# A change to a kernel

A Trainium2 kernel in raw Bass. Each change is traced through the code before it is run; then its result is given, and at the end why.

## The inputs

From the reference program:

~~~python
kernel_name = 'mk_recurrent_d2_jaxref_r8_50f9f7'
~~~

The reference program's inputs, by name, type and shape:

~~~text
L0_attn_x: float32 [8, 256, 256]
L0_attn_W_qkv: float32 [256, 768]
L0_attn_W_o: float32 [256, 256]
L0_ffn_W1: float32 [1024, 256]
L0_ffn_W2: float32 [256, 1024]
L0_ffn_W3: float32 [1024, 256]
L1_attn_wq: float32 [2048, 256]
L1_attn_wk: float32 [2048, 256]
L1_attn_wv: float32 [2048, 256]
L1_attn_wo: float32 [256, 2048]
L1_attn_q_norm_w: float32 [128]
L1_attn_k_norm_w: float32 [128]
L1_attn_rope_cos: float32 [256, 64]
L1_attn_rope_sin: float32 [256, 64]
L1_ffn_gate_w: float32 [16, 256]
L1_ffn_gate_b: float32 [16]
L1_ffn_w1_shared: float32 [256, 176]
L1_ffn_w2_shared: float32 [176, 256]
L1_ffn_w3_shared: float32 [256, 176]
L1_ffn_w1_routed: float32 [16, 256, 176]
L1_ffn_w2_routed: float32 [16, 176, 256]
L1_ffn_w3_routed: float32 [16, 256, 176]
~~~

## The kernel

This version passes the check below. Parts that the changes do not touch are left out, as marked.

~~~python
import concourse.bass as bass
from concourse import mybir
from contextlib import ExitStack
F32 = mybir.dt.float32
F32R = mybir.dt.float32r
BF16 = mybir.dt.bfloat16
ALU = mybir.AluOpType
ACT = mybir.ActivationFunctionType
AX = mybir.AxisListType
P = 128
NB, T, D = 8, 256, 256
TT, KD = T // P, D // P
NT = NB * TT
H0, E0 = 16, 16
GH = 4
NG = H0 // GH
GR = GH * E0
KR = GR + 2
FF = 1024
NJ = FF // P
# ... lines 21 to 23 left out
NE, TOPK, HE = 16, 4, 176
# ... lines 25 to 28 left out
def build(nc, x, pack_qk, pack_vo, pack_w1, pack_w3, pack_w2, pack_attn, pack_moe, gate_b, q_norm, k_norm,
          rope_cosT, rope_sinT, ident_c, hadamard_c, tri_add_c, tri_mul_c, alibi_q_c, alibi_k_c, head_mask_c, before_c, out):
    ctx = ExitStack()
    with ctx:
        def sem(name):
            return ctx.enter_context(nc.semaphore(name))
# ... lines 35 to 39 left out
        xs_all = sb("x_all", [P, NT, D])
        probT = sb("probT", [P, NB * T], F32R)
        ident = sb("ident", [P, P])
        raw = sb("raw", [P, 2, 2048])
        qk_scale = sb("qk_scale", [P, H1])
        tri_mul = sb("tri_mul", [P, P])
        half_pow = sb("half_pow", [P, 8])
        a_stack = ExitStack()
        def sa(name, shape, dt=F32):
            return sb(name, shape, dt, a_stack)
        wqk_h, wqk_l = sa("wqk_h", [P, KD, NG * P], F32R), sa("wqk_l", [P, KD, NG * P], F32R)
        w1_h, w1_l = sa("w1_h", [P, KD, FF], F32R), sa("w1_l", [P, KD, FF], F32R)
# ... lines 52 to 67 stand in the diff
        pex = sa("pex", [P, 3, GH, P])
        pT0 = sa("pT0", [P, 3, GH, P])
        rden0 = sa("rden0", [P, NG, TT, GH])
        y0 = sa("y0", [P, TT, D])
        th0, hid = sa("th0", [P, 2, T]), sa("hid", [P, 2, T])
        hid_h, hid_l = sa("hid_h", [P, 4, T], F32R), sa("hid_l", [P, 4, T], F32R)
        wvo_h, wvo_l = sa("wvo_h", [P, 1280], F32R), sa("wvo_l", [P, 1280], F32R)
        gate_bias, before = sa("gate_bias", [P, NE]), sa("before", [P, NE, NE])
        st1, mv1, ve1, rs1 = sa("st1", [P, TT, 6]), sa("mv1", [P, TT, 2]), sa("ve1", [P, TT]), sa("rs1", [P, TT])
        waited = sa("waited", [P, 1])
        xn1 = sa("xn1", [P, TT, D])
        yT0h, yT0l = sa("yT0h", [P, KD, T], F32R), sa("yT0l", [P, KD, T], F32R)
        s0 = sa("s0", [P, TT, D])
        gate0 = sa("gate0", [P, TT, D])
        xT1h_c, xT1l_c = sa("xT1h_c", [P, KD, T], F32R), sa("xT1l_c", [P, KD, T], F32R)
        lgT = sa("lgT", [P, T])
        r_th, r_sc = sa("r_th", [P, TT, NE]), sa("r_sc", [P, TT, NE])
        r_gt, r_ge = sa("r_gt", [P, TT, NE, NE]), sa("r_ge", [P, TT, NE, NE])
        r_rank, r_w = sa("r_rank", [P, TT, NE]), sa("r_w", [P, TT, NE])
        r_sum, r_p = sa("r_sum", [P, TT]), sa("r_p", [P, TT, NE])
        r_split = sa("r_split", [P, TT, P], F32R)
# ... lines 89 to 115 left out
        x0_loaded, x_loaded, consts_loaded = sem("x0_loaded"), sem("x_loaded"), sem("consts_loaded")
        ident_loaded, w2_loaded = sem("ident_loaded"), sem("w2_loaded")
        raw_loaded = [sem("raw_loaded0"), sem("raw_loaded1")]
        out_stored = sem("out_stored")
        consts_made, rope_made, pow_made = sem("consts_made"), sem("rope_made"), sem("pow_made")
        wa_hi, wa_lo = sem("wa_hi"), sem("wa_lo")
        fw_step, fw_hi, fw_lo, fw_done, w2_hi, w2_lo = (sem(n) for n in (
            "fw_step", "fw_hi", "fw_lo", "fw_done", "w2_hi", "w2_lo"))
        xT0_ps, qk0_ps, v0_ps, s0_ps, pT0_ps, y0_ps, yT0_ps, o0_ps, up_ps, down_ps = (sem(n) for n in (
            "xT0_ps", "qk0_ps", "v0_ps", "s0_ps", "pT0_ps", "y0_ps", "yT0_ps", "o0_ps", "up_ps", "down_ps"))
        xT1_ps, lgT_ps, lg_ps, probT_ps = (sem(n) for n in ("xT1_ps", "lgT_ps", "lg_ps", "probT_ps"))
        xT0h_sb, v0_sb, exp0, pT0_sb, yT0h_sb, s0_sb, th0_sb, hidh_sb = (sem(n) for n in (
# ... lines 128 to 135 stand in the diff
        xT0l_sb, xT1l_sb, max0, z0_sb, hid_sb, hidl_sb = (sem(n) for n in (
            "xT0l_sb", "xT1l_sb", "max0", "z0_sb", "hid_sb", "hidl_sb"))
        rden0_sb, y0_sb, yT0l_sb, gf_sb, sgf_sb, x1_sb, route, split_sb = (sem(n) for n in (
            "rden0_sb", "y0_sb", "yT0l_sb", "gf_sb", "sgf_sb", "x1_sb", "route", "split_sb"))
        split_hi = sem("split_hi")
        qk1_ps, v1_ps, qT1_ps, kT1_ps, s1_ps, y1_ps, yT1_ps, o1_ps = (sem(n) for n in (
            "qk1_ps", "v1_ps", "qT1_ps", "kT1_ps", "s1_ps", "y1_ps", "yT1_ps", "o1_ps"))
        xs_sb, sq_sb, v1_sb, qT1_sb, tanh1, exp1, yT1h_sb, bw_hi = (sem(n) for n in (
            "xs_sb", "sq_sb", "v1_sb", "qT1_sb", "tanh1", "exp1", "yT1h_sb", "bw_hi"))
        ssq_sb, msq_sb, rstd_sb, qn_sb, masked1 = (sem(n) for n in ("ssq_sb", "msq_sb", "rstd_sb", "qn_sb", "masked1"))
        kT1_sb, rden1_sb, y1_sb, yT1l_sb, acc1, bw_lo, v1_ones = (sem(n) for n in (
            "kT1_sb", "rden1_sb", "y1_sb", "yT1l_sb", "acc1", "bw_lo", "v1_ones"))
        up1_ps, gate_ps, prob_ps, down1_ps, gT_ps = (sem(n) for n in ("up1_ps", "gate_ps", "prob_ps", "down1_ps", "gT_ps"))
        h3_sb, u_sb, th1_sb, wu_sb, z1_sb, z1h_sb, z1l_sb, acc_sb = (sem(n) for n in (
            "h3_sb", "u_sb", "th1_sb", "wu_sb", "z1_sb", "z1h_sb", "z1l_sb", "acc_sb"))
        cw_hi, cw_lo, rows_made, tho_sb, go_sb, so_sb, o_sb_made = (sem(n) for n in (
            "cw_hi", "cw_lo", "rows_made", "tho_sb", "go_sb", "so_sb", "o_sb_made"))
        N_CONST = 12
        def after(eng, s, value):
            if isinstance(value, int) and value <= 0:
                return
            eng.wait_ge(s, value)
        A_LOADS, C_PAIRS = 4, NC // 2
        def raw_ready(eng, n):
# ... lines 160 to 166 stand in the diff
        def _(sp):
            sp.dma_start(xs_all[:, 0:TT, :], x[0].rearrange("(t p) d -> p t d", p=P)).then_inc(x0_loaded, 16)
            sp.dma_start(ident[:], ident_c).then_inc(ident_loaded, 16)
            sp.dma_start(raw[:, 0, 0:KD * NG * P], pack_qk).then_inc(raw_loaded[0], 16)
            for dst, src in ((head_mask, head_mask_c), (tri_add32, tri_add_c),
                             (hadamard, hadamard_c), (tri_mul, tri_mul_c), (before, before_c)):
                sp.dma_start(dst[:], src).then_inc(consts_loaded, 16)
            sp.dma_start(alibi_q, alibi_q_c).then_inc(consts_loaded, 16)
            sp.dma_start(alibi_k, alibi_k_c).then_inc(consts_loaded, 16)
            sp.dma_start(gate_bias[:], gate_b.partition_broadcast(P)).then_inc(consts_loaded, 16)
            sp.dma_start(norm_w[:, 0:1], q_norm).then_inc(consts_loaded, 16)
            sp.dma_start(norm_w[:, 1:2], k_norm).then_inc(consts_loaded, 16)
# ... lines 179 to 198 left out
            def store_norm(b):
                sp.wait_ge(xT1l_sb, b + 1)
                for s, part in enumerate((xT1h_c, xT1l_c)):
                    sp.dma_start(xT1_dram[s, bass.ds(b, 1)].rearrange("a p n -> p (a n)"),
                                 part[:].bitcast(F32).rearrange("p k t -> p (k t)")).then_inc(xT1_stored, 16)
            def load_norm(b):
                sp.wait_ge(xT1_stored, 32 * (b + 1) if b == NB - 1 else 32 * (NB - 1))
                for s, part in enumerate((xT1h, xT1l)):
                    sp.dma_start(part[:, :, b * T:(b + 1) * T].bitcast(F32),
# ... lines 208 to 242 left out
        def _(pe):
# ... lines 244 to 251 left out
                o = banks[0][:, :].rearrange("p (k t) -> p k t", k=KD)
                for t in range(TT):
                    for k in range(KD):
                        last = pe.transpose(o[:, k, t * P:(t + 1) * P], xn0[:, t, k * P:(k + 1) * P], ident[:])
                last.then_inc(xT0_ps, 1)
            def up(b, j):
                n = UP_BANK[j]
                o = banks[n][:, :].rearrange("p (g t) -> p g t", g=2)
                for g, (wh, wl) in enumerate(((w1_h, w1_l), (w3_h, w3_l))):
                    for k in range(KD):
                        last = three(o[:, g, :], wh[:, k, j * P:(j + 1) * P], wl[:, k, j * P:(j + 1) * P],
# ... lines 263 to 268 stand in the diff
                for i, (qt, kt) in enumerate(((0, 0), (1, 0), (1, 1))):
                    o, c = trio[:, i, :], slice(qt * P, (qt + 1) * P)
                    q = [v[0:KR, g, c] for v in (qT0h, qT0l)]
                    k = [v[0:KR, g % 2, :, kt * P:(kt + 1) * P] for v in (kz0h, kz0l)]
                    if qt == kt:
                        pe.matmul(o, ident_b[:], tri_add[:].rearrange("p h k -> p (h k)"), start=True, stop=False)
                    o = o.rearrange("p (h k) -> p h k", h=GH)
                    pe.matmul(o, q[0], k[0], start=qt != kt, stop=False)
                    pe.matmul(o, q[0], k[1], start=False, stop=False)
                    last = pe.matmul(o, q[1], k[0], start=False, stop=True)
                last.then_inc(s0_ps, 1)
            def probs_T(b, g, blocks):
                pe.wait_ge(exp0, 4 * b + g + 1)
                for i in blocks:
                    n = 3 * g + i
                    after(pe, pT0_sb, 12 * b + n - 1)
                    o = more[:, n % 2, :].rearrange("p (h q) -> p h q", h=GH)
                    for h in range(GH):
                        last = pe.transpose(o[:, h, :], pex[:, i, h, :], ident[:])
                    last.then_inc(pT0_ps, 1)
            def mix(b, g):
# ... lines 290 to 293 left out
                o = banks[n][:, 0:TT * GH * (E0 + 1)].rearrange("p (t h e) -> p t h e", t=TT, h=GH)
                for h in range(GH):
                    hh = g * GH + h
# ... lines 297 to 300 left out
            def down(b, j):
                pe.wait_ge(hidl_sb, 8 * b + j + 1)
                o = more[:, 2, :].rearrange("p (t d) -> p t d", t=TT)
                for t in range(TT):
                    c = slice(t * P, (t + 1) * P)
# ... lines 306 to 308 left out
                    last = pe.matmul(o[:, t, :], hid_h[:, j % 4, c], w2_l[:, j, :], start=False, stop=j == NJ - 1,
                                     skip_group_check=True)
                last.then_inc(down_ps, 1)
            def norm_T1(b, n=0):
                pe.wait_ge(xn1_sb, 2 * b + 2)
                o = banks[n][:, :].rearrange("p (k t) -> p k t", k=KD)
                for t in range(TT):
                    for k in range(KD):
                        last = pe.transpose(o[:, k, t * P:(t + 1) * P], xn1[:, t, k * P:(k + 1) * P], ident[:])
                last.then_inc(xT1_ps, 1)
# ... lines 319 to 335 left out
            def out_T(b):
                pe.wait_ge(y0_sb, 4 * b + 4)
                o = banks[0][:, :].rearrange("p (k t) -> p k t", k=KD)
                for tt in range(TT):
                    for k in range(KD):
                        last = pe.transpose(o[:, k, tt * P:(tt + 1) * P], y0[:, tt, k * P:(k + 1) * P], ident[:])
                last.then_inc(yT0_ps, 1)
            def project_out(b):
# ... lines 344 to 346 left out
                for tt in range(TT):
                    for k in range(KD):
                        c = slice(tt * P, (tt + 1) * P)
# ... lines 350 to 353 left out
            def queries_keys(b, pair):
                o = banks[1][:, :].rearrange("p (g t) -> p g t", g=2)
                for n in range(2):
                    c = slice((2 * pair + n) * P, (2 * pair + n + 1) * P)
# ... lines 358 to 361 left out
            def values(b):
                o = banks[0][:, :].rearrange("p (t d) -> p t d", t=TT)
                wv = [w[:, 0:512].rearrange("p (k d) -> p k d", k=KD) for w in (wvo_h, wvo_l)]
                for tt in range(TT):
                    for k in range(KD):
                        c = slice(tt * P, (tt + 1) * P)
# ... lines 368 to 371 left out
            def batch(b, first, final):
# ... lines 373 to 379 left out
                pe.wait_ge(qT0l_sb, 2 * b + 1)
# ... lines 381 to 385 left out
                if first:
                    pe.wait_ge(consts_made, 1)
                    pe.wait_ge(alibi_lo, 2)
# ... lines 389 to 391 left out
                pe.wait_ge(qT0l_sb, 2 * b + 2)
# ... lines 393 to 402 left out
                if not first:
                    norm_T1(t)
                if first:
                    pe.wait_ge(fw_lo, 1)
                    pe.wait_ge(hid_sb, 4)
                    for i in range(4):
                        if i >= 2:
                            pe.wait_ge(w2_lo, i - 1)
                        c = slice(2 * i, 2 * i + 2)
                        o = banks[i % 2][:, :].rearrange("p (j d) -> p j d", j=2)
                        pe.matmul(o, hadamard_r[:], w2_h[:, c, :], start=True, stop=False)
                        pe.matmul(o, hadamard_r[:], w2_l[:, c, :], start=False, stop=True).then_inc(fw_done, 1)
# ... lines 415 to 474 left out
            def project_qk(n, i, tt):
                b, par = i % NB, (i // NB) % 2
                w = [v[:, par, 0:1024].rearrange("p (k c) -> p k c", k=KD) for v in (bw_h, bw_l)]
                c = slice(b * T + tt * P, b * T + (tt + 1) * P)
# ... lines 479 to 483 left out
            def project_v(n, i):
# ... lines 485 to 487 left out
                for tt in range(TT):
                    c = slice(b * T + tt * P, b * T + (tt + 1) * P)
# ... lines 490 to 538 left out
            def project_o(n, i):
# ... lines 540 to 543 left out
                for tt in range(TT):
                    c = slice(tt * P, (tt + 1) * P)
# ... lines 546 to 550 left out
            def unit_pair(w, first):
                for i in range(2 * NB):
# ... lines 553 to 581 left out
                    if first and i == 0:
                        norm_T1(t, 1)
# ... lines 584 to 617 left out
            def hidden_up(m, i):
                par, blk, c, r = (i // 8) % 2, (i % 8) // 2, i % 2, i % 2
                cols = slice(blk * BLK, (blk + 1) * BLK)
                for s, o, read, done in ((0, b1[r], u_sb, up1_ps), (1, b3[r], h3_sb, gate_ps)):
# ... lines 622 to 627 left out
                    last.then_inc(done, 1)
# ... lines 629 to 633 left out
            def hidden_down(m, i):
# ... lines 635 to 639 left out
                for k in range(KD):
                    d = slice(k * P, (k + 1) * P)
# ... lines 642 to 670 left out
                o = banks[n % 2][:, :].rearrange("p (t d) -> p t d", t=TT)
                for t in range(TT):
                    c = (n % 2) * T + t * P
                    for k in range(KD):
                        last = pe.transpose(o[:, t, k * P:(k + 1) * P], g_o[:, k, c:c + P], ident[:])
                last.then_inc(gT_ps, 1)
        @block.scalar
        def _(act):
            raw_ready(act, 0)
            act.activation(wqk_h[:].rearrange("p k c -> p (k c)"), raw[:, 0, 0:KD * NG * P], ACT.Copy).then_inc(wa_hi, 1)
            def norm_T0(b):
                act.wait_ge(xT0_ps, b + 1)
# ... lines 683 to 699 stand in the diff
                    for h in range(GH):
                        c = slice(h * P, (h + 1) * P)
                        if t == 0:
                            o, i = pex[:, 0, h, :], trio[:, 0, c]
                        else:
                            o, i = pex[:, 1:3, h, :], trio[:, 1:3, c]
                        last = act.activation(o, i, ACT.Exp, bias=nmax[:, g, t, h:h + 1])
                last.then_inc(exp0, 1)
            def probs_T(b, g, blocks):
                after(act, y0_ps, 4 * b + g)
                for i in blocks:
                    n = 3 * g + i
                    act.wait_ge(pT0_ps, 12 * b + n + 1)
                    act.activation(pT0[:, i, :, :].rearrange("p h q -> p (h q)"), more[:, n % 2, :], ACT.Copy)\
# ... lines 714 to 719 left out
            def hidden_hi(b, j):
                act.wait_ge(hid_sb, 8 * b + j + 1)
                after(act, down_ps, 8 * b + j - 3)
                act.activation(hid_h[:, j % 4, :], hid[:, j % 2, :], ACT.Copy).then_inc(hidh_sb, 1)
# ... lines 724 to 728 left out
            def norm_T1(b, n=0):
                act.wait_ge(xT1_ps, b + 1)
                after(act, xT1_stored, 32 * b)
                after(act, lgT_ps, b)
                act.activation(xT1h_c[:].rearrange("p k t -> p (k t)"), banks[n][:, :], ACT.Copy).then_inc(xT1h_sb, 1)
            def logits_T(b, n=0):
                act.wait_ge(lgT_ps, b + 1)
                act.activation(lgT[:], banks[n][:, 0:T], ACT.Copy).then_inc(lgT_sb, 1)
# ... lines 737 to 740 left out
            def route_T(b, n=0):
                act.wait_ge(probT_ps, b + 1)
                act.activation(probT[:, bass.ds(b * T, T)], banks[n][:, 0:T], ACT.Copy).then_inc(probT_sb, 1)
            def project_out(b):
                act.wait_ge(o0_ps, b + 1)
                after(act, x1_sb, b)
                act.activation(s0[:].rearrange("p t d -> p (t d)"), banks[0][:, :], ACT.Copy).then_inc(s0_sb, 1)
            def ffn_hi(n, w):
                raw_ready(act, n)
                act.activation(w[:].rearrange("p k c -> p (k c)"), raw[:, n % 2, :], ACT.Copy).then_inc(wa_hi, 1)
            def batch(b, first, final):
                t = b - 1
                if not first:
                    gate_out(t)
# ... lines 755 to 765 stand in the diff
                               ACT.Copy).then_inc(v0_sb, 1)
                if first:
                    ffn_hi(3, w3_h)
                gate_tanh(b, 0)
# ... lines 770 to 789 stand in the diff
                        act.wait_ge(fw_done, i + 1)
                        act.activation(w2_h[:, 2 * i:2 * i + 2, :].rearrange("p j d -> p (j d)"), banks[i % 2][:, :],
                                       ACT.Copy, scale=0.5 * float(FF) ** -0.5).then_inc(w2_hi, 1)
                gate_tanh(b, 4)
                if not first:
                    logits_T(t)
                hidden_hi(b, 4)
                probs_T(b, 1, (0, 1))
                gate_tanh(b, 5)
                probs_T(b, 1, (2,))
                exps(b, 2)
# ... lines 801 to 817 left out
                act.activation(yT0h[:].rearrange("p k t -> p (k t)"), banks[0][:, :], ACT.Copy).then_inc(yT0h_sb, 1)
            norm_T0(0)
            act.wait_ge(consts_loaded, 16 * N_CONST)
            act.activation(qT0h[GR:KR, :, :].rearrange("p g t -> p (g t)"), alibi_q, ACT.Copy)\
               .then_inc(alibi_hi, 1)
            act.activation(kz0h[GR:KR, :, :, :].rearrange("p g h t -> p (g h t)"),
                           alibi_k, ACT.Copy).then_inc(alibi_hi, 1)
            raw_ready(act, 1)
            act.activation(wvo_h[:], raw[:, 1, 0:1280], ACT.Copy).then_inc(wa_hi, 1)
# ... lines 827 to 832 left out
            def unit_hi(v, par, q):
# ... lines 834 to 837 left out
                c = slice(512 * q, 512 * q + 512)
                act.activation(bw_h[:, par, c], raw[:, raw_half, c], ACT.Copy).then_inc(bw_hi, 1)
# ... lines 840 to 849 left out
            def step(n, i, first, last_unit, next_unit):
                def live(lag):
                    return not first or i >= lag
                for tt in range(TT):
# ... lines 854 to 856 left out
                    act.activation(xs[:, i % 2, tt, :, :, :].rearrange("p s h e -> p (s h e)"), banks[tt][:, :],
                                   ACT.Copy).then_inc(xs_sb, 1)
# ... lines 859 to 863 left out
                act.activation(v1[:, i % 4, :, :, 0:E1], banks[0][:, :].rearrange("p (t h e) -> p t h e", t=TT, h=2),
                               ACT.Copy).then_inc(v1_sb, 1)
                if first and i == 0:
                    norm_T1(t, 1)
# ... lines 868 to 880 left out
            def key_query(n, i):
                act.wait_ge(qT1_ps, n + 1)
                act.activation(qT1[:, i % 2, :, :].rearrange("p h t -> p (h t)"), trio[:, 2, :], ACT.Copy)\
# ... lines 884 to 888 left out
            def out_hi(n, i):
                act.wait_ge(yT1_ps, n + 1)
                after(act, o1_ps, n - 1)
                act.activation(yT1h[:, i % 2, :, :].rearrange("p h t -> p (h t)"), trio[:, 2, :], ACT.Copy)\
# ... lines 893 to 909 left out
            def pair_hi(p, par, q):
# ... lines 911 to 914 left out
                c = slice(512 * q, 512 * q + 512)
                act.activation(cw_h[:, par, c], raw[:, raw_half, c], ACT.Copy).then_inc(cw_hi, 1)
            def pair_rows(p, par):
                act.activation(rows_cur[:, par, :, :].rearrange("p c h -> p (c h)"),
                               raw[:, (A_LOADS + NU + par) % 2, 1536:1536 + 2 * P], ACT.Copy).then_inc(rows_made, 1)
            def expert_step(m, i, shared):
# ... lines 921 to 923 left out
                act.activation(h3[:, r, :], trio[:, r, :], ACT.Copy).then_inc(h3_sb, 1)
# ... lines 925 to 932 left out
                act.activation(z1h[:, r, :], z1[:, r, :], ACT.Copy).then_inc(z1h_sb, 1)
# ... lines 934 to 954 left out
        def _(dve):
# ... lines 956 to 959 left out
            def f32(ap):
                return ap.bitcast(F32)
            def lo(out, full, hi):
                return dve.tensor_tensor(out=out, in0=full, in1=f32(hi), op=ALU.subtract)
# ... lines 964 to 982 left out
            def normalise(b, xn, mv, rs, rs_sem, xn_sem):
                dve.wait_ge(rs_sem, b + 1)
                for t in range(TT):
                    dve.tensor_scalar(out=xn[:, t, :], in0=tile(b, t), scalar1=mv[:, t, 0:1], scalar2=rs[:, t:t + 1],
                                      op0=ALU.subtract, op1=ALU.mult).then_inc(xn_sem, 1)
            stats(0, st0, mv0, ve0, st0_sb, mv0_sb, ve0_sb)
            normalise(0, xn0, mv0, rs0, rs0_sb, xn0_sb)
            raw_ready(dve, 0)
            dve.wait_ge(wa_hi, 1)
            lo(wqk_l[:].rearrange("p k c -> p (k c)"), raw[:, 0, 0:KD * NG * P], wqk_h[:].rearrange("p k c -> p (k c)"))\
                .then_inc(wa_lo, 1)
            def norm_T0(b):
# ... lines 995 to 1009 stand in the diff
                   qT0h[0:GR, 2 * pair:2 * pair + 2, :].rearrange("p g t -> p (g t)")).then_inc(qT0l_sb, 1)
            def maxima(b, g):
                dve.wait_ge(s0_ps, 4 * b + g + 1)
                dve.tensor_reduce(out=nmax[:, g, 0, :], in_=trio[:, 0, :].rearrange("p (h k) -> p h k", h=GH),
                                  axis=AX.X, op=ALU.max, negate=True).then_inc(max0, 1)
                dve.tensor_reduce(out=nmax[:, g, 1, :], in_=trio[:, 1:3, :].rearrange("p c (h k) -> p h c k", h=GH),
                                  axis=AX.XY, op=ALU.max, negate=True).then_inc(max0, 1)
            def hidden(b, j):
                n = UP_BANK[j]
                r = j % 2
                dve.wait_ge(th0_sb, 8 * b + j + 1)
                dve.scalar_tensor_tensor(out=th0[:, r, :], in0=th0[:, r, :], scalar=1.0, in1=banks[n][:, 0:T],
                                         op0=ALU.add, op1=ALU.mult).then_inc(z0_sb, 1)
                dve.wait_ge(z0_sb, 8 * b + j + 1)
                after(dve, hidl_sb, 8 * b + j - 1)
                dve.tensor_tensor(out=hid[:, r, :], in0=banks[n][:, T:2 * T], in1=th0[:, r, :], op=ALU.mult)\
                   .then_inc(hid_sb, 1)
            def heads_out(b, g):
                n = MIX_BANK[g]
                dve.wait_ge(y0_ps, 4 * b + g + 1)
                o = banks[n][:, 0:TT * GH * (E0 + 1)].rearrange("p (t h e) -> p t h e", t=TT, h=GH)
                dve.reciprocal(out=rden0[:, g, :, :], in_=o[:, :, :, E0]).then_inc(rden0_sb, 1)
                dve.wait_ge(rden0_sb, 4 * b + g + 1)
                y = y0[:, :, g * GH * E0:(g + 1) * GH * E0].rearrange("p t (h e) -> p t h e", h=GH)
                dve.tensor_tensor(out=y, in0=o[:, :, :, 0:E0],
                                  in1=rden0[:, g, :, :].unsqueeze(3).to_broadcast([P, TT, GH, E0]), op=ALU.mult)\
                   .then_inc(y0_sb, 1)
            def gate_out(b):
                dve.wait_ge(thf_sb, b + 1)
                flat = gate0[:].rearrange("p t d -> p (t d)")
                dve.scalar_tensor_tensor(out=flat, in0=flat, scalar=1.0, in1=more[:, 2, :], op0=ALU.add, op1=ALU.mult)\
                   .then_inc(gf_sb, 1)
            def gate_s(b):
                dve.wait_ge(gf_sb, b + 1)
                dve.wait_ge(s0_sb, b + 1)
                dve.tensor_tensor(out=gate0[:], in0=gate0[:], in1=s0[:], op=ALU.mult).then_inc(sgf_sb, 1)
            def residual(b):
                dve.wait_ge(sgf_sb, b + 1)
                dve.scalar_tensor_tensor(out=seq(b), in0=gate0[:], scalar=0.5, in1=seq(b), op0=ALU.mult, op1=ALU.add)\
                   .then_inc(x1_sb, 1)
            def norm_T1(b, n=0):
                dve.wait_ge(xT1h_sb, b + 1)
                lo(xT1l_c[:].rearrange("p k t -> p (k t)"), banks[n][:, :], xT1h_c[:].rearrange("p k t -> p (k t)"))\
                    .then_inc(xT1l_sb, 1)
            def router(b):
# ... lines 1055 to 1061 left out
                link(dve.scalar_tensor_tensor(out=r_sc[:], in0=r_th[:], scalar=0.5,
                                              in1=gate_bias[:].unsqueeze(1).to_broadcast([P, TT, NE]),
                                              op0=ALU.mult, op1=ALU.add))
                other, own = r_sc[:].unsqueeze(2).to_broadcast(four), r_sc[:].unsqueeze(3).to_broadcast(four)
                link(dve.tensor_tensor(out=r_ge[:], in0=other, in1=own, op=ALU.is_ge))
                link(dve.tensor_tensor(out=r_ge[:], in0=r_ge[:], in1=before[:].unsqueeze(1).to_broadcast(four),
                                       op=ALU.mult))
# ... lines 1069 to 1071 left out
                link(dve.scalar_tensor_tensor(out=r_w[:], in0=r_rank[:], scalar=float(TOPK), in1=r_sc[:],
                                              op0=ALU.is_lt, op1=ALU.mult))
                link(dve.tensor_reduce(out=r_sum[:], in_=r_w[:], axis=AX.X, op=ALU.add))
                link(dve.reciprocal(out=r_sum[:], in_=r_sum[:]))
                link(dve.tensor_tensor(out=r_p[:], in0=r_w[:], in1=r_sum[:].unsqueeze(2).to_broadcast([P, TT, NE]),
                                       op=ALU.mult))
# ... lines 1078 to 1080 left out
                lo(r_split[:, :, NE:2 * NE], r_p[:], r_split[:, :, 0:NE]).then_inc(split_sb, 1)
            def butterfly(k):
# ... lines 1083 to 1089 left out
                dve.tensor_tensor(out=o[:, :, k % 2, :], in0=i[:, :, 0, :], in1=i[:, :, 1, :],
                                  op=(ALU.add, ALU.subtract)[k % 2]).then_inc(fw_step, 1)
            def hadamard_lo():
                dve.wait_ge(fw_hi, 1)
                lo(w2_l[:].rearrange("p j d -> p (j d)"), raw[:, 1, :], w2_h[:].rearrange("p j d -> p (j d)"))\
                    .then_inc(fw_lo, 1)
                for i in range(4):
                    dve.wait_ge(w2_hi, i + 1)
                    c = slice(2 * i, 2 * i + 2)
                    dve.scalar_tensor_tensor(out=w2_l[:, c, :].rearrange("p j d -> p (j d)"), in0=banks[i % 2][:, :],
                                             scalar=0.5 * float(FF) ** -0.5,
                                             in1=f32(w2_h[:, c, :]).rearrange("p j d -> p (j d)"),
                                             op0=ALU.mult, op1=ALU.subtract).then_inc(w2_lo, 1)
            def batch(b, first, final):
                t = b - 1
                def beside(*steps):
                    for k in steps if first else ():
                        butterfly(k)
                def ffn_lo(n, wl, wh):
                    dve.wait_ge(wa_hi, n + 1)
# ... lines 1110 to 1123 stand in the diff
                if not first:
                    gate_s(t)
                beside(0)
                hidden(b, 0)
                if not first:
# ... lines 1129 to 1135 stand in the diff
                hidden(b, 2)
                beside(3, 4)
                if not first:
                    normalise(t, xn1, mv1, rs1, rs1_sb, xn1_sb)
                maxima(b, 1)
                beside(5)
# ... lines 1142 to 1148 stand in the diff
                hidden(b, 4)
                maxima(b, 2)
                if not final:
                    stats(b + 1, st0, mv0, ve0, st0_sb, mv0_sb, ve0_sb)
                hidden(b, 5)
                heads_out(b, 1)
                if not first:
                    router(t)
                maxima(b, 3)
                hidden(b, 6)
                heads_out(b, 2)
                if not final:
# ... lines 1161 to 1166 left out
                lo(yT0l[:].rearrange("p k t -> p (k t)"), banks[0][:, :], yT0h[:].rearrange("p k t -> p (k t)"))\
# ... lines 1168 to 1171 left out
            lo(wvo_l[:], raw[:, 1, 0:1280], wvo_h[:]).then_inc(wa_lo, 1)
            dve.wait_ge(alibi_hi, 2)
            lo(qT0l[GR:KR, :, :].rearrange("p g t -> p (g t)"), alibi_q,
               qT0h[GR:KR, :, :].rearrange("p g t -> p (g t)")).then_inc(alibi_lo, 1)
            lo(kz0l[GR:KR, :, :, :].rearrange("p g h t -> p (g h t)"),
               alibi_k,
               kz0h[GR:KR, :, :, :].rearrange("p g h t -> p (g h t)")).then_inc(alibi_lo, 1)
            dve.wait_ge(consts_loaded, 16 * N_CONST)
            dve.tensor_copy(ident_b[:], ident[:])
            dve.tensor_copy(tri_add[:], tri_add32[:].unsqueeze(1).to_broadcast([P, GH, P]))
            dve.tensor_copy(hadamard_r[:], hadamard[:])
# ... lines 1183 to 1190 left out
            def unit_lo(v, par, q):
                half = (A_LOADS + par) % 2
                dve.wait_ge(bw_hi, 4 * v + q + 1)
                c = slice(512 * q, 512 * q + 512)
                lo(bw_l[:, par, c], raw[:, half, c], bw_h[:, par, c]).then_inc(bw_lo, 1)
            def squares(n, i, tt):
                dve.wait_ge(xs_sb, 2 * n + tt + 1)
                x_qk = xs[:, i % 2, tt, :, :, :].rearrange("p s h e -> p (s h e)")
                dve.tensor_tensor(out=sq[:, tt, :], in0=x_qk, in1=x_qk, op=ALU.mult).then_inc(sq_sb, 1)
# ... lines 1200 to 1202 left out
            def mean_squares(n, i):
                dve.wait_ge(ssq_sb, 2 * n + 2)
                dve.tensor_scalar(out=msq[:, i % 2, :], in0=ssq[:, i % 2, :, :].rearrange("p t h -> p (t h)"),
                                  scalar1=1.0 / E1, scalar2=RMS_EPS, op0=ALU.mult, op1=ALU.add).then_inc(msq_sb, 1)
            def key_T(n, i, unit):
                dve.wait_ge(kT1_ps, n + 1)
                dve.tensor_tensor(out=kT1[:, i % 2, :, :], in0=more[:, 2, :].rearrange("p (h t) -> p h t", h=2),
                                  in1=qk_scale[:, bass.ds(2 * unit, 2)].unsqueeze(2).to_broadcast([P, 2, T]),
                                  op=ALU.mult).then_inc(kT1_sb, 1)
            def heads_out1(n, i):
# ... lines 1213 to 1216 left out
                dve.tensor_tensor(out=y1[:, i % 2, :, :, :], in0=o[:, :, :, 0:E1],
                                  in1=rden1[:, i % 2, :, :].unsqueeze(3).to_broadcast([P, TT, 2, E1]), op=ALU.mult)\
# ... lines 1219 to 1228 left out
            def out_lo(n, i):
                dve.wait_ge(yT1h_sb, n + 1)
                lo(yT1l[:, i % 2, :, :].rearrange("p h t -> p (h t)"), trio[:, 2, :],
                   yT1h[:, i % 2, :, :].rearrange("p h t -> p (h t)")).then_inc(yT1l_sb, 1)
            def unit_pair(w, first, final):
                for i in range(2 * NB):
# ... lines 1235 to 1240 left out
                    if first and i == 0:
                        norm_T1(t, 1)
# ... lines 1243 to 1275 left out
            def pair_lo(p, par, q):
                half = (A_LOADS + NU + par) % 2
                dve.wait_ge(cw_hi, 3 * p + q + 1)
                c = slice(512 * q, 512 * q + 512)
                lo(cw_l[:, par, c], raw[:, half, c], cw_h[:, par, c]).then_inc(cw_lo, 1)
# ... lines 1281 to 1290 left out
            def four_chunks(w, first, final):
                for i in range(16):
                    m, r = 16 * w + i, i % 2
                    shared = final and i >= 8
                    if shared:
                        dve.wait_ge(th1_sb, m + 1)
                        dve.scalar_tensor_tensor(out=u[:, r, :], in0=th1[:, r, :], scalar=1.0, in1=banks[r][:, :],
                                                 op0=ALU.add, op1=ALU.mult).then_inc(u_sb, 1)
                    else:
                        dve.wait_ge(up1_ps, m + 1)
                        dve.wait_ge(h3_sb, m + 1)
                        dve.tensor_tensor(out=u[:, r, :], in0=banks[r][:, :], in1=h3[:, r, :], op=ALU.mult)\
# ... lines 1303 to 1306 left out
                        dve.tensor_tensor(out=w_u[:, r, :], in0=prob, in1=u[:, r, :], op=ALU.mult).then_inc(wu_sb, 1)
# ... lines 1308 to 1310 left out
                    if shared:
                        dve.wait_ge(u_sb, m + 1)
                        dve.wait_ge(h3_sb, m + 1)
                        dve.tensor_tensor(out=z1[:, r, :], in0=u[:, r, :], in1=h3[:, r, :], op=ALU.mult)\
                           .then_inc(z1_sb, 1)
                    else:
                        dve.wait_ge(wu_sb, m + 1)
                        dve.wait_ge(th1_sb, m + 1)
                        dve.scalar_tensor_tensor(out=z1[:, r, :], in0=th1[:, r, :], scalar=1.0, in1=w_u[:, r, :],
                                                 op0=ALU.add, op1=ALU.mult).then_inc(z1_sb, 1)
# ... lines 1321 to 1329 left out
            for n in range(NBLK):
                dve.wait_ge(tho_sb, n + 1)
                after(dve, gT_ps, 2 * n)
                dve.scalar_tensor_tensor(out=g_o[:], in0=th_o[:], scalar=1.0, in1=acc[:, :, n * BLK:(n + 1) * BLK],
                                         op0=ALU.add, op1=ALU.mult).then_inc(go_sb, 1)
                for b in (2 * n, 2 * n + 1):
                    dve.wait_ge(gT_ps, b + 1)
                    s = s_acc[:, 2 * b:2 * b + 2, :].rearrange("p t d -> p (t d)")
                    dve.tensor_tensor(out=s, in0=banks[b % 2][:, :], in1=s, op=ALU.mult).then_inc(so_sb, 1)
                    dve.wait_ge(so_sb, b + 1)
                    xb = xs_all[:, 2 * b:2 * b + 2, :].rearrange("p t d -> p (t d)")
                    dve.scalar_tensor_tensor(out=xb, in0=s, scalar=0.25, in1=xb, op0=ALU.mult, op1=ALU.add)\
                       .then_inc(o_sb_made, 1)
        @block.gpsimd
        def _(pool):
            pool.memset(half_pow[:], -0.5).then_inc(pow_made, 1)
            pool.memset(v0[:, :, :, E0:E0 + 1], 1.0).then_inc(pow_made, 1)
            pool.memset(r_split[:].bitcast(F32).rearrange("p t e -> p (t e)"), 0.0).then_inc(pow_made, 1)
            def inverse_root(b, ve, rs, ve_sem, rs_sem):
                pool.wait_ge(ve_sem, b + 1)
                pool.tensor_tensor(out=rs[:], in0=ve[:], in1=half_pow[:, 0:TT], op=ALU.pow).then_inc(rs_sem, 1)
# ... lines 1351 to 1361 stand in the diff
                pool.tensor_tensor(out=hid_l[:, j % 4, :], in0=hid[:, j % 2, :], in1=hid_h[:, j % 4, :].bitcast(F32),
                                   op=ALU.subtract).then_inc(hidl_sb, 1)
            def batch(b, first, final):
# ... lines 1365 to 1371 stand in the diff
                    inverse_root(t, ve1, rs1, ve1_sb, rs1_sb)
# ... lines 1373 to 1381 stand in the diff
                for j in range(5, NJ):
                    hidden_lo(b, j)
            batch(0, True, False)
            col = [norm_w[:, s:s + 1].to_broadcast([P, H1]) for s in range(2)]
            pool.tensor_tensor(out=cosT_sb[:], in0=cosT_sb[:], in1=cosT_sb[:], op=ALU.mult).then_inc(rope_made, 1)
            pool.tensor_tensor(out=sinT_sb[:], in0=sinT_sb[:], in1=sinT_sb[:], op=ALU.mult).then_inc(rope_made, 1)
            pool.wait_ge(rope_made, 2)
            pool.tensor_tensor(out=cosT_sb[:], in0=cosT_sb[:], in1=sinT_sb[:], op=ALU.add).then_inc(rope_made, 1)
            pool.wait_ge(rope_made, 3)
            pool.tensor_tensor(out=cosT_sb[:], in0=cosT_sb[:], in1=col[0], op=ALU.mult).then_inc(rope_made, 1)
            pool.wait_ge(rope_made, 4)
            pool.tensor_tensor(out=cosT_sb[:], in0=cosT_sb[:], in1=col[1], op=ALU.mult).then_inc(rope_made, 1)
            pool.wait_ge(rope_made, 5)
            pool.tensor_scalar(out=qk_scale[:], in0=cosT_sb[:], scalar1=float(E1) ** -0.5 / CAP, scalar2=0.0,
                               op0=ALU.mult, op1=ALU.add).then_inc(rope_made, 1)
# ... lines 1397 to 1402 left out
            def norm_q(n, i):
# ... lines 1404 to 1407 left out
                for tt in range(TT):
                    last = pool.tensor_tensor(out=qn[:, r, tt, :, :], in0=xs[:, r, tt, 0, :, :],
                                              in1=rstd[:, r, 4 * tt:4 * tt + 2].unsqueeze(2).to_broadcast([P, 2, E1]),
                                              op=ALU.mult)
                last.then_inc(qn_sb, 1)
            def mask(n, i):
                pool.wait_ge(exp1, n + 1)
                p = pT1[:, i % 2, :, :].rearrange("p h (c t) -> p h c t", c=3)[:, :, ::2, :]
                pool.tensor_tensor(out=p, in0=p, in1=tri_mul[:].unsqueeze(1).unsqueeze(1).to_broadcast([P, 2, 2, P]),
                                   op=ALU.mult).then_inc(masked1, 1)
# ... lines 1418 to 1429 left out
            def four_chunks(w):
                for i in range(16):
                    m, r = 16 * w + i, i % 2
                    pool.wait_ge(z1h_sb, m + 1)
                    pool.tensor_tensor(out=z1l[:, r, :], in0=z1[:, r, :], in1=z1h[:, r, :].bitcast(F32),
                                       op=ALU.subtract).then_inc(z1l_sb, 1)
            with pool.Fori(0, NC // 4) as w:
                four_chunks(w)
def _layouts(x, W_qkv, W_o, W1, W2, W3, wq, wk, wv, wo, gate_w, w1s, w2s, w3s, w1r, w2r, w3r):
# ... lines 1439 to 1442 left out
    qk = chunks(W_qkv[:, :2 * D].reshape(D, 2, NG, GR).transpose(0, 2, 1, 3).reshape(D, 2 * D)).reshape(P, -1)
# ... lines 1444 to 1447 left out
    for n in range(NU):
        r = slice(2 * E1 * n, 2 * E1 * (n + 1))
# ... lines 1450 to 1465 left out
    for n in range(NC // 2):
        c = slice(2 * P * n, 2 * P * (n + 1))
# ... lines 1468 to 1477 left out
def _constants():
# ... lines 1479 to 1481 left out
    hadamard = np.array([[1.0]])
    while hadamard.shape[0] < P:
        hadamard = np.block([[hadamard, hadamard], [hadamard, -hadamard]])
    slopes = f(2.0) ** (f(-8.0) / np.arange(1, H0 + 1, dtype=f))
    alibi_q, alibi_k = np.zeros((2, NG, T), f), np.zeros((2, 2, GH, T), f)
    for g in range(NG):
        alibi_q[g // 2, g] = 1
        alibi_k[g // 2, g % 2] = slopes[g * GH:(g + 1) * GH, None] * np.arange(T, dtype=f)
    head_mask = np.zeros((P, GH), f)
    for h in range(GH):
        head_mask[h * E0:(h + 1) * E0, h] = f(E0) ** f(-0.5)
    before = np.broadcast_to((np.arange(NE)[None, :] < np.arange(NE)[:, None]), (P, NE, NE))
    return dict(ident_c=np.eye(P, dtype=f), hadamard_c=hadamard.astype(f),
                tri_add_c=np.where(r[None, :] <= r[:, None], 0.0, -1e30).astype(f),
                tri_mul_c=(r[:, None] <= r[None, :]).astype(f), alibi_q_c=alibi_q.reshape(2, -1),
                alibi_k_c=alibi_k.reshape(2, -1), head_mask_c=head_mask,
                before_c=np.ascontiguousarray(before, f))
# ... lines 1499 to 1518 left out
~~~

## The check

Each version is built for the chip and then run in the instruction-level simulator with its race detector on. The run must end, and the outputs must be finite and agree with the reference within bounds. A version can fail by a data race, a semaphore race, a deadlock, NaN or inf, wrong values, a read of memory that it has not written, or a refusal by the build. The simulator fills memory that was never written with NaN and refuses most reads of bytes that still belong to an earlier tile.

## Change 1, to the kernel above

~~~diff
--- before.py
+++ after.py
@@ -52,16 +52,16 @@
         w3_h, w3_l = sa("w3_h", [P, KD, FF], F32R), sa("w3_l", [P, KD, FF], F32R)
         w2_h, w2_l = sa("w2_h", [P, NJ, D], F32R), sa("w2_l", [P, NJ, D], F32R)
         w2_a = sa("w2_a", [P, NJ * D])
-        hadamard, hadamard_r = sa("hadamard", [P, P]), sa("hadamard_r", [P, P], F32R)
+        hadamard_r = sa("hadamard_r", [P, P], F32R)
         ident_b, tri_add = sa("ident_b", [P, P], BF16), sa("tri_add", [P, GH, P], BF16)
-        tri_add32 = sa("tri_add32", [P, P])
         head_mask = sa("head_mask", [P, GH])
         cosT_sb, sinT_sb, norm_w = sa("cosT_sb", [P, H1]), sa("sinT_sb", [P, H1]), sa("norm_w", [P, 2])
         st0, mv0, ve0, rs0 = sa("st0", [P, TT, 6]), sa("mv0", [P, TT, 2]), sa("ve0", [P, TT]), sa("rs0", [P, TT])
         xn0 = sa("xn0", [P, TT, D])
         xT0h, xT0l = sa("xT0h", [P, KD, T], F32R), sa("xT0l", [P, KD, T], F32R)
         qT0h, qT0l = sa("qT0h", [P, NG, T], F32R), sa("qT0l", [P, NG, T], F32R)
-        kT0, kz0 = sa("kT0", [P, 2, T]), sa("kz0", [P, GH, T])
+        kT0 = sa("kT0", [P, 2, T])
+        kT0h, kT0l = sa("kT0h", [P, NG, T], F32R), sa("kT0l", [P, NG, T], F32R)
         kz0h, kz0l = sa("kz0h", [P, 2, GH, T], F32R), sa("kz0l", [P, 2, GH, T], F32R)
         v0 = sa("v0", [P, TT, H0, E0 + 1])
         nmax = sa("nmax", [P, NG, 2, GH])
@@ -128,8 +128,8 @@
             "xT0h_sb", "v0_sb", "exp0", "pT0_sb", "yT0h_sb", "s0_sb", "th0_sb", "hidh_sb"))
         thf_sb, xT1h_sb, lgT_sb, rth_sb, probT_sb = (sem(n) for n in (
             "thf_sb", "xT1h_sb", "lgT_sb", "rth_sb", "probT_sb"))
-        kT0_sb, qT0h_sb, qT0l_sb, kz0_sb, kz0h_sb, kz0l_sb, alibi_hi, alibi_lo, xT1_stored = (sem(n) for n in (
-            "kT0_sb", "qT0h_sb", "qT0l_sb", "kz0_sb", "kz0h_sb", "kz0l_sb", "alibi_hi", "alibi_lo", "xT1_stored"))
+        kT0_sb, kT0h_sb, kT0l_sb, qT0h_sb, qT0l_sb, kz0h_sb, kz0l_sb, alibi_hi, alibi_lo, xT1_stored = (sem(n) for n in (
+            "kT0_sb", "kT0h_sb", "kT0l_sb", "qT0h_sb", "qT0l_sb", "kz0h_sb", "kz0l_sb", "alibi_hi", "alibi_lo", "xT1_stored"))
         xT1_loaded = [sem(f"xT1_loaded{b}") for b in range(NB)]
         st0_sb, mv0_sb, ve0_sb, rs0_sb, xn0_sb = (sem(n) for n in ("st0_sb", "mv0_sb", "ve0_sb", "rs0_sb", "xn0_sb"))
         st1_sb, mv1_sb, ve1_sb, rs1_sb, xn1_sb = (sem(n) for n in ("st1_sb", "mv1_sb", "ve1_sb", "rs1_sb", "xn1_sb"))
@@ -160,7 +160,8 @@
             eng.wait_ge(raw_loaded[n % 2], 16 * (n // 2 + 1))
         UP_BANK = (1, 0, 1, 1, 1, 1, 0, 1)
         MIX_BANK = (0, 0, 1, 1)
-        alibi_q = kz0[GR:KR, :, :].rearrange("p h t -> p (h t)")
+        hadamard, tri_add32 = y0[:, 0, 0:P], y0[:, 0, P:2 * P]
+        alibi_q = pex[GR:KR, 0:2, :, :].rearrange("p c h t -> p (c h t)")
         alibi_k = xs_all[GR:KR, NT // 2:NT, :].rearrange("p t d -> p (t d)")
         block = ctx.enter_context(nc.Block())
         @block.sync
@@ -263,6 +264,7 @@
                                      xT0h[:, k, :], xT0l[:, k, :], k == 0, k == KD - 1)
                 last.then_inc(up_ps, 1)
             def scores(b, g):
+                pe.wait_ge(kz0h_sb, 4 * b + g + 1)
                 pe.wait_ge(kz0l_sb, 4 * b + g + 1)
                 pe.wait_ge(qT0l_sb, 2 * b + g // 2 + 1)
                 after(pe, exp0, 4 * b + g)
@@ -683,17 +685,14 @@
                 act.activation(xT0h[:].rearrange("p k t -> p (k t)"), banks[0][:, :], ACT.Copy).then_inc(xT0h_sb, 1)
             def queries_keys(b, pair):
                 act.wait_ge(qk0_ps, 2 * b + pair + 1)
-                after(act, kz0_sb, 4 * b + 2 * pair)
+                after(act, kT0l_sb, 2 * b + pair)
                 act.activation(kT0[0:GR, :, :].rearrange("p g t -> p (g t)"), banks[1][GR:2 * GR, :], ACT.Copy)\
                    .then_inc(kT0_sb, 1)
                 after(act, s0_ps, 4 * (b - 1) + 2 * pair + 2)
                 act.activation(qT0h[0:GR, 2 * pair:2 * pair + 2, :].rearrange("p g t -> p (g t)"),
                                banks[1][0:GR, :], ACT.Copy).then_inc(qT0h_sb, 1)
-            def head_keys(b, g):
-                act.wait_ge(kz0_sb, 4 * b + g + 1)
-                after(act, s0_ps, 4 * b + g - 1)
-                act.activation(kz0h[0:GR, g % 2, :, :].rearrange("p h t -> p (h t)"),
-                               kz0[0:GR, :, :].rearrange("p h t -> p (h t)"), ACT.Copy).then_inc(kz0h_sb, 1)
+                act.wait_ge(kT0_sb, 2 * b + pair + 1)
+                act.activation(kT0h[0:GR, 2 * pair:2 * pair + 2, :], kT0[0:GR, :, :], ACT.Copy).then_inc(kT0h_sb, 1)
             def exps(b, g):
                 act.wait_ge(max0, 8 * b + 2 * g + 2)
                 for t in range(TT):
@@ -755,11 +754,9 @@
                 queries_keys(b, 0)
                 if not first:
                     project_out(t)
-                head_keys(b, 0)
                 queries_keys(b, 1)
                 if first:
                     ffn_hi(2, w1_h)
-                head_keys(b, 1)
                 act.wait_ge(v0_ps, b + 1)
                 after(act, y0_ps, 4 * b)
                 act.activation(v0[:, :, :, 0:E0], banks[0][:, :].rearrange("p (t h e) -> p t h e", t=TT, h=H0),
@@ -770,20 +767,18 @@
                 exps(b, 0)
                 gate_tanh(b, 1)
                 hidden_hi(b, 0)
-                head_keys(b, 2)
                 hidden_hi(b, 1)
                 gate_tanh(b, 2)
                 probs_T(b, 0, (0, 1))
                 gate_tanh(b, 3)
                 probs_T(b, 0, (2,))
+                if not first:
+                    norm_T1(t)
                 exps(b, 1)
-                if not first:
-                    norm_T1(t)
                 if first:
                     act.wait_ge(fw_step, 6)
                     act.activation(w2_h[:].rearrange("p j d -> p (j d)"), raw[:, 1, :], ACT.Copy).then_inc(fw_hi, 1)
                 hidden_hi(b, 2)
-                head_keys(b, 3)
                 hidden_hi(b, 3)
                 if first:
                     for i in range(4):
@@ -995,15 +990,16 @@
                 dve.wait_ge(xT0h_sb, b + 1)
                 lo(xT0l[:].rearrange("p k t -> p (k t)"), banks[0][:, :], xT0h[:].rearrange("p k t -> p (k t)"))\
                     .then_inc(xT0l_sb, 1)
-            def head_keys(b, g):
-                dve.wait_ge(kT0_sb, 2 * b + g // 2 + 1)
-                after(dve, kz0l_sb, 4 * b + g)
-                dve.tensor_tensor(out=kz0[0:GR, :, :], in0=kT0[0:GR, g % 2, :].unsqueeze(1).to_broadcast([GR, GH, T]),
+            def keys_lo(b, pair):
+                dve.wait_ge(kT0h_sb, 2 * b + pair + 1)
+                c = slice(2 * pair, 2 * pair + 2)
+                lo(kT0l[0:GR, c, :], kT0[0:GR, :, :], kT0h[0:GR, c, :]).then_inc(kT0l_sb, 1)
+            def first_head_keys(b):
+                dve.wait_ge(kT0h_sb, 2 * b + 1)
+                after(dve, s0_ps, 4 * b - 1)
+                dve.tensor_tensor(out=kz0h[0:GR, 0, :, :], in0=f32(kT0h[0:GR, 0, :]).unsqueeze(1).to_broadcast([GR, GH, T]),
                                   in1=head_mask[0:GR, :].unsqueeze(2).to_broadcast([GR, GH, T]), op=ALU.mult)\
-                   .then_inc(kz0_sb, 1)
-            def head_keys_lo(b, g):
-                dve.wait_ge(kz0h_sb, 4 * b + g + 1)
-                lo(kz0l[0:GR, g % 2, :, :], kz0[0:GR, :, :], kz0h[0:GR, g % 2, :, :]).then_inc(kz0l_sb, 1)
+                   .then_inc(kz0h_sb, 1)
             def queries_lo(b, pair):
                 dve.wait_ge(qT0h_sb, 2 * b + pair + 1)
                 lo(qT0l[0:GR, 2 * pair:2 * pair + 2, :].rearrange("p g t -> p (g t)"), banks[1][0:GR, :],
@@ -1110,14 +1106,14 @@
                     lo(wl[:].rearrange("p k c -> p (k c)"), raw[:, n % 2, :], wh[:].rearrange("p k c -> p (k c)"))\
                         .then_inc(wa_lo, 1)
                 queries_lo(b, 0)
-                head_keys(b, 0)
-                head_keys_lo(b, 0)
+                keys_lo(b, 0)
+                first_head_keys(b)
                 if not first:
                     gate_out(t)
-                head_keys(b, 1)
                 if first:
                     ffn_lo(2, w1_l, w1_h)
                 queries_lo(b, 1)
+                keys_lo(b, 1)
                 if first:
                     ffn_lo(3, w3_l, w3_h)
                 maxima(b, 0)
@@ -1129,7 +1125,6 @@
                     residual(t)
                 beside(1)
                 hidden(b, 1)
-                head_keys(b, 2)
                 beside(2)
                 if not first:
                     stats(t, st1, mv1, ve1, st1_sb, mv1_sb, ve1_sb, b)
@@ -1142,7 +1137,6 @@
                 hidden(b, 3)
                 if not first:
                     norm_T1(t)
-                head_keys(b, 3)
                 if first:
                     hadamard_lo()
                 heads_out(b, 0)
@@ -1351,11 +1345,16 @@
             pool.wait_ge(pow_made, 3)
             inverse_root(0, ve0, rs0, ve0_sb, rs0_sb)
             pool.wait_ge(consts_loaded, 16 * N_CONST)
-            def head_keys_lo(b, g, before):
-                pool.wait_ge(kz0h_sb, 4 * b + g + 1)
+            def head_keys(b, g, parts, before):
+                pool.wait_ge(kT0l_sb, 2 * b + g // 2 + 1)
+                after(pool, s0_ps, 4 * b + g - 1)
                 after(pool, hidl_sb, before)
-                pool.tensor_tensor(out=kz0l[0:GR, g % 2, :, :], in0=kz0[0:GR, :, :],
-                                   in1=kz0h[0:GR, g % 2, :, :].bitcast(F32), op=ALU.subtract).then_inc(kz0l_sb, 1)
+                for part, k, done in (("hi", kT0h, kz0h_sb), ("lo", kT0l, kz0l_sb)):
+                    if part in parts:
+                        pool.tensor_tensor(out=(kz0h if part == "hi" else kz0l)[0:GR, g % 2, :, :],
+                                           in0=k[0:GR, g, :].bitcast(F32).unsqueeze(1).to_broadcast([GR, GH, T]),
+                                           in1=head_mask[0:GR, :].unsqueeze(2).to_broadcast([GR, GH, T]), op=ALU.mult)\
+                            .then_inc(done, 1)
                 pool.wait_ge(kz0l_sb, 4 * b + g + 1)
             def hidden_lo(b, j):
                 pool.wait_ge(hidh_sb, 8 * b + j + 1)
@@ -1365,7 +1364,8 @@
                 t = b - 1
                 if not first:
                     pool.wait_ge(rs0_sb, b + 1)
-                head_keys_lo(b, 1, NJ * b)
+                head_keys(b, 0, ("lo",), NJ * b)
+                head_keys(b, 1, ("hi", "lo"), NJ * b)
                 hidden_lo(b, 0)
                 hidden_lo(b, 1)
                 if not first:
@@ -1373,9 +1373,9 @@
                 hidden_lo(b, 2)
                 if not first:
                     pool.wait_ge(rs1_sb, b)
-                head_keys_lo(b, 2, NJ * b + 3)
-                head_keys_lo(b, 3, NJ * b + 3)
+                head_keys(b, 2, ("hi", "lo"), NJ * b + 3)
                 hidden_lo(b, 3)
+                head_keys(b, 3, ("hi", "lo"), NJ * b + 4)
                 hidden_lo(b, 4)
                 if not final:
                     inverse_root(b + 1, ve0, rs0, ve0_sb, rs0_sb)
~~~

### Trace

1. Hunks in order.
 - SBUF: drops `hadamard`, `tri_add32` (512 B each) and `kz0` (4096 B); adds `kT0h`, `kT0l` (4096 B each). Net +3072 B per partition.
 - Semaphores: `kz0_sb` out, `kT0h_sb` and `kT0l_sb` in.
 - Aliases: `hadamard`, `tri_add32` become halves of `y0[:, 0, :]`; `alibi_q` becomes `pex[GR:KR, 0:2]`.
 - PE `scores`: new wait on `kz0h_sb`.
 - ACT: `head_keys` removed; `queries_keys` waits `kT0l_sb` and also writes `kT0h`.
 - ACT `batch`: four `head_keys` calls removed; `norm_T1(t)` goes ahead of `exps(b, 1)`.
 - DVE: `head_keys` and `head_keys_lo` replaced by `keys_lo` and `first_head_keys`, with call sites moved.
 - Pool: `head_keys_lo` replaced by `head_keys`, which writes `kz0h` and `kz0l`; schedule altered.

2. `alibi_q` shape and lifetime. Rows 64..65 of `pex[:, 0:2, :, :]` hold 2*4*128 = 1024 values, equal to NG*T. The DMA fills them; ACT reads them for `alibi_hi`, DVE for `alibi_lo`. Can `exps(0, 0)` overwrite them too early? It waits `max0`, which follows `s0_ps`, and PE has `pe.wait_ge(alibi_lo, 2)` for the first batch. `alibi_lo` itself follows `alibi_hi`. Both reads precede the write.

3. `hadamard` and `tri_add32`. The `consts_loaded` DMAs write `y0[:, 0, 0:256]`, and `tensor_copy` reads it after `dve.wait_ge(consts_loaded, 16 * N_CONST)`. The first later writer is `heads_out(0, 0)`, behind `y0_ps`, behind scores, behind `pe.wait_ge(consts_made, 1)`. The line that raises `consts_made` is left out. Nothing printed contradicts this order.

4. `kT0`, `kT0h`, `kT0l` reuse. ACT writes `kT0` for (b, pair) after `kT0l_sb >= 2b+pair`, the completed `keys_lo` that read the previous pair. ACT reads its own `kT0` after `act.wait_ge(kT0_sb, 2 * b + pair + 1)`. `kT0h` pair 0 of batch b is rewritten after `s0_ps >= 4b-2`, so scores for groups 0 and 1 of b-1 are done, and those waited for the multiplications that read it. Pair 1 waits `s0_ps >= 4b`. `keys_lo` follows `kT0h_sb`, so `kT0l` is protected the same way.

5. Operands. DVE and Pool take two SBUF inputs starting at partition 0, shapes [64, 4, 256] with broadcasts; no PSUM operand reaches Pool. The mask value is 16**-0.5 = 0.25, a power of two, so masking after the high/low split leaves the values equal. Rows 64..65 of `kz0h` and `kz0l` still come from the alibi writes.

6. Slot reuse of `kz0h`/`kz0l`, parity g % 2. Pool for g waits `s0_ps >= 4b+g-1`, which ends scores(g-2): for g = 2 that is 4b+1, for g = 3 it is 4b+2. DVE for g = 0 waits `s0_ps >= 4b-1`, the end of scores(b-1, 2), the last user of slot 0. These close.

7. Possible cycle from the moves. `norm_T1(t)` on ACT needs `xT1_ps`, then PE's `xn1_sb`, then DVE `normalise(t)`, which sits after `hidden(b, 2)`; that needs `gate_tanh(b, 2)`, earlier on ACT. Pool's `inverse_root(t)` comes before `hidden_lo(b, 2)` and needs only `hidden_hi(b, 1)`, also earlier. Pool `head_keys(b, 3)` after `hidden_lo(b, 3)` needs `hidden_hi(b, 3)`, which does not need scores(b, 3). PE lines 393 to 402 are left out; no cycle shows in the printed ones.

8. Now who raises `kz0h_sb`. DVE `first_head_keys(b)` gives one increment per batch, meant as number 4b+1. Pool's `head_keys(b, g, ("hi", "lo"), ...)` for g = 1, 2, 3 gives numbers 4b+2 to 4b+4. Two engines now raise one semaphore. Is Pool's g = 1 increment ordered after DVE's g = 0 increment?
 Take b = 0. Pool `head_keys(0, 0, ("lo",), 0)` waits `kT0l_sb >= 1`, raised by `keys_lo(0, 0)`, which stands before `first_head_keys(0)` on DVE. Pool writes `kz0l` slot 0, raises `kz0l_sb` to 1, and waits for its own increment. Pool `head_keys(0, 1, ...)` then waits `kT0l_sb >= 1` (g // 2 = 0), `s0_ps >= 0` (skipped) and `hidl_sb >= 0` (skipped). It multiplies into `kz0h` slot 1 and raises `kz0h_sb`. No wait here depends on `first_head_keys(0)` having finished.
 For b = 3, the waits are `kT0l_sb >= 7`, `s0_ps >= 12`, `hidl_sb >= 24`. The second concerns batch 2's scores, the third batch 2's hidden steps. The last batch is alike with 15, 28 and 56.

9. What the waiter sees. PE `scores(b, 0)` has `pe.wait_ge(kz0h_sb, 4 * b + g + 1)`, value 1 at b = 0. Either DVE's increment or Pool's g = 1 increment can meet it. Does the companion `kz0l_sb >= 1` order DVE? That increment is Pool's g = 0 low part, depending only on `keys_lo`. `qT0l_sb >= 1` comes from `queries_lo(b, 0)`, earlier still on DVE. So, from the printed waits inside `scores`, nothing proves `kz0h` slot 0 complete. PE also waits `qT0l_sb >= 2 * b + 2`, behind `first_head_keys` on DVE, but the call of `scores(b, 0)` stands in left-out lines, and the two increments stay mutually unordered in any case.

10. Contrast with the removed chain. Formerly `kz0l_sb` also had two producers, but DVE `head_keys(b, 1)` held `after(dve, kz0l_sb, 4 * b + g)` before `kz0_sb`, then ACT `kz0h_sb`, then Pool. That put DVE's increment before Pool's. The removed blocks took this chain with them. In time, DVE's single multiplication would normally finish before Pool's two (the Trainium skill's GPSIMD page puts two-input Pool work at about half DVE's rate), so values would probably be right; the ordering is still absent.

11. Boundary between batches: Pool's increment 4b for (b-1, 3) against DVE's for batch b. `kT0h_sb >= 2b+1` follows ACT's batch b-1, whose last exps rest on `s0_ps` 4b; the exact lines are left out, and no fault appears there.

12. Forecast. Aliases, reuse and liveness close. The remaining fault is the wait for 4b+1 on `kz0h_sb`, which an unordered Pool increment can meet in place of DVE's. It is structural, arises in the first batch, and is a semaphore race; a data race on `kz0h` slot 0 is its consequence and ranks second.

Verdict before the run: it fails with a semaphore race (chance of passing: 10 in 100).

### Result

The version failed with a semaphore race.

~~~text
SemaphoreRace: Pool (I-10113) increments semaphore 151:kz0h_sb from 1 to 2 and is not ordered after PE (I-274)'s wait for it >= 1, which can be met by DVE (I-7591) (incremented it to 1) and also by this update: on hardware the wait may pass after either.
~~~

## Trying a fix

Steps 8 and 9 found it: DVE's I-7591 is `first_head_keys(0)`, taking `kz0h_sb` to 1; Pool's I-10113 is the g = 1 high part, taking it to 2; PE's I-274 is the wait for 1 in `scores(0, 0)`. Pool must first wait for DVE's increment.

~~~diff
--- before.py
+++ after.py
@@ -1366,4 +1366,5 @@
                     pool.wait_ge(rs0_sb, b + 1)
                 head_keys(b, 0, ("lo",), NJ * b)
+                pool.wait_ge(kz0h_sb, 4 * b + 1)
                 head_keys(b, 1, ("hi", "lo"), NJ * b)
                 hidden_lo(b, 0)
~~~

Only DVE can bring `kz0h_sb` to 4b+1, so Pool's next increment follows the one PE counts. DVE's increment in the next batch follows `maxima(b, 3)`, hence PE's wait for 4b+4. No cycle appears: `first_head_keys` directly follows `keys_lo(b, 0)`, which Pool already awaits, and needs only earlier scores. The left-out lines around the moved `norm_T1` and the aliases of `y0` and `pex` may still hide a second fault. Chance of passing: 83 in 100.

The patched version passed the check.

The pass bears out that the added wait orders Pool's increment behind DVE's; the patched version was not run on a chip. It cures the fault, giving up only the overlap of Pool's group-1 work with `first_head_keys`. "Pool must first wait" is too strong: a separate semaphore for group 0 would also serve. "Needs only earlier scores" omits `kT0h_sb` at 2b+1, which `keys_lo(b, 0)` already awaits.

## Why change 1 failed

An increment that a wait did not count is safe if it is ordered after that wait, or after the increments that the wait counted. Before the change, only ACT's `head_keys` raised `kz0h_sb`. A chip could be harmed: if Pool came first, and the left-out call of `scores(b, 0)` stands before PE's wait `qT0l_sb >= 2 * b + 2`, PE could read `kz0h` slot 0 unfinished.

The trace in hindsight. Steps 8 and 9 decided it: they list the two producers, test Pool's waits at b = 0, and show that `kz0l_sb >= 1` does not cover DVE's write.

Step 7 is false in one word: Pool's `inverse_root(t, ...)` does not need "only" `hidden_hi(b, 1)`, because it also waits on `ve1_sb`, which DVE's `stats(t, ...)` call is given before `normalise(t, ...)`; no cycle follows from it. Step 5's shapes fit the multiplications alone: `keys_lo` subtracts at [64, 2, 256] without a broadcast, and no fault follows from it.

Step 3 rests on the left-out increment of `consts_made`, step 7 on unprinted PE lines, and step 11 on left-out lines, although the `s0_ps` wait of DVE's printed `maxima(b, 3)` call, as made in the earlier batch, also orders that boundary. The patched version keeps the aliases, slot reuse and moved calls of steps 2 to 7, so those doubts are settled for the check. The data race on `kz0h` slot 0 that step 12 ranked second is absent there, because only DVE's increment can now meet PE's wait for group 0.

To carry over. When a change lets two engines raise one semaphore, check for each counted wait that every increment it does not count is ordered after that wait or after the increments it counts.
